# A change to a kernel

A Trainium2 kernel in raw Bass for eight cores. Each change is traced through the code before it is run; then its result is given, and at the end why.

## The inputs

From the reference program:

~~~python
kernel_name = 'mk_sandwich_d1_jaxref_1024_f1374e'
def setup_inputs(seed: int = 0):
    np.random.seed(seed)
    _w = jnp.asarray
    def _L0_attn_setup():
        import math
        import jax, jax.numpy as jnp
        import numpy as np
        D_MODEL = 1024
        N_HEADS = 16
        D_K = D_MODEL // N_HEADS
        EPS = 1e-06
        def _kernel_feats(data, P):
            norm = 1.0 / math.sqrt(math.sqrt(D_K))
            proj = jnp.einsum('bhnd,fd->bhnf', data * norm, P)
            return jax.nn.relu(proj) + 1e-06
        key = jax.random.key(seed)
        ks = jax.random.split(key, 10)
        B, N = (4, 8192)
        s = 1.0 / math.sqrt(D_MODEL)
        inp = {'x': jax.random.normal(ks[0], (B, N, D_MODEL), jnp.float32), 'Wq': jax.random.normal(ks[1], (D_MODEL, D_MODEL), jnp.float32) * s, 'bq': jnp.zeros((D_MODEL,), jnp.float32), 'Wk': jax.random.normal(ks[2], (D_MODEL, D_MODEL), jnp.float32) * s, 'bk': jnp.zeros((D_MODEL,), jnp.float32), 'Wv': jax.random.normal(ks[3], (D_MODEL, D_MODEL), jnp.float32) * s, 'bv': jnp.zeros((D_MODEL,), jnp.float32), 'Wo': jax.random.normal(ks[4], (D_MODEL, D_MODEL), jnp.float32) * s, 'bo': jnp.zeros((D_MODEL,), jnp.float32), 'P': jax.random.normal(ks[5], (D_K, D_K), jnp.float32)}
        return inp
    _L0_attn_in = _L0_attn_setup()
    def _L0_ffn_setup():
        import jax, jax.numpy as jnp
        import numpy as np
        MANT_BITS = 8
        _PWL_X = jnp.linspace(-4.0, 4.0, 33, dtype=jnp.float32)
        _PWL_Y = 0.5 * _PWL_X * (1.0 + jax.lax.erf(_PWL_X / jnp.sqrt(jnp.float32(2.0))))
        def float2fix(x, mantissa_bits):
            s = jnp.float32(2.0 ** mantissa_bits)
            q = jnp.round(x * s) / s
            return x + jax.lax.stop_gradient(q - x)
        def pwlin_gelu_basic(x, mantissa_bits_in, mantissa_bits_out):
            xq = float2fix(x, mantissa_bits_in)
            y = jnp.interp(xq, _PWL_X, _PWL_Y)
            y = jnp.where(xq > 4.0, xq, jnp.where(xq < -4.0, jnp.float32(0.0), y))
            return float2fix(y, mantissa_bits_out)
        key = jax.random.key(seed)
        k_x, k_w1, k_b1, k_w2, k_b2 = jax.random.split(key, 5)
        dim, ff_dim = (1024, 4096)
        B, S = (32, 512)
        sc1 = 1.0 / np.sqrt(dim)
        sc2 = 1.0 / np.sqrt(ff_dim)
        return {'x': jax.random.normal(k_x, (B, S, dim), dtype=jnp.float32), 'w1': jax.random.uniform(k_w1, (dim, ff_dim), jnp.float32, -sc1, sc1), 'b1': jax.random.uniform(k_b1, (ff_dim,), jnp.float32, -sc1, sc1), 'w2': jax.random.uniform(k_w2, (ff_dim, dim), jnp.float32, -sc2, sc2), 'b2': jax.random.uniform(k_b2, (dim,), jnp.float32, -sc2, sc2)}
    _L0_ffn_in = _L0_ffn_setup()
    _d = {
        "L0_attn_x": _L0_attn_in["x"],
        "L0_attn_Wq": _L0_attn_in["Wq"],
        "L0_attn_bq": _L0_attn_in["bq"],
        "L0_attn_Wk": _L0_attn_in["Wk"],
        "L0_attn_bk": _L0_attn_in["bk"],
        "L0_attn_Wv": _L0_attn_in["Wv"],
        "L0_attn_bv": _L0_attn_in["bv"],
        "L0_attn_Wo": _L0_attn_in["Wo"],
        "L0_attn_bo": _L0_attn_in["bo"],
        "L0_attn_P": _L0_attn_in["P"],
        "L0_ffn_w1": _L0_ffn_in["w1"],
        "L0_ffn_b1": _L0_ffn_in["b1"],
        "L0_ffn_w2": _L0_ffn_in["w2"],
        "L0_ffn_b2": _L0_ffn_in["b2"],
    }
    _x0 = _d["L0_attn_x"]
    _d["L0_attn_x"] = jax.random.normal(jax.random.fold_in(jax.random.key(seed), 1), (32, 2048, 1024), dtype=_x0.dtype)
    del _x0
    return _d
~~~

## The kernel

This version passes the check below. Parts that the changes do not touch are left out, as marked.

~~~python
import contextlib
import numpy as np
import ml_dtypes
import concourse.bass as bass
import concourse.mybir as mybir
from concourse.bass_utils import run_bass_kernel_spmd
F32 = mybir.dt.float32
BF16 = mybir.dt.bfloat16
I32 = mybir.dt.int32
AF = mybir.ActivationFunctionType
ALU = mybir.AluOpType
BFNP = ml_dtypes.bfloat16
AX = mybir.AxisListType.X
B, N, D, H, DK, FF = 32, 2048, 1024, 16, 64, 4096
NCORES = 8
BCORE = B // NCORES
NT = BCORE * N // 128
NBLK = NT // 2
NQ = 8
# ... lines 20 to 26 stand in the diff
MAGIC = 49152.0
def build_program():
    nc = bass.Bass("TRN2", target_bir_lowering=False)
    def inp(name, shape, dt=F32):
        return nc.dram_tensor(name, shape, dt, kind="ExternalInput").ap()
    xin = inp("xin", [BCORE, N, D])
    wq_n = inp("wq_n", [D, D])
    wk_n = inp("wk_n", [D, D])
    wv_t = inp("wv_t", [D, D])
# ... lines 36 to 47 left out
    yout = nc.dram_tensor("yout", [BCORE, N, D], F32, kind="ExternalOutput").ap()
    qscr = nc.dram_tensor("qscr", [NBLK, 256, D], BF16).ap()
    mscr = nc.dram_tensor("mscr", [BCORE, 128, 8 * D], BF16).ap()
# ... lines 51 to 55 left out
    with es:
        sems = {}
        def sem(name):
            if name not in sems:
                sems[name] = es.enter_context(nc.semaphore("s_" + name))
            return sems[name]
        base = 16512
        KB = 1024
        def sb(name, kb, cols, dt):
            off = base + int(kb * KB)
            return nc.alloc_sbuf_tensor_at(name, [128, cols], dt, offset=off, align_bytes=32)[:]
# ... lines 67 to 76 left out
        wv = sb("wv", 80, 8 * D, BF16)
        stk = sb("stk", 96, 8 * D, BF16)
        wqp = sb("wqp", 96, 8 * D, BF16)
        wo = sb("wo", 112, 8 * D, BF16)
        xr = [sb(f"xr{i}", k, D, F32) for i, k in enumerate((128, 132, 136, 140, 156, 160))]
        xn = [sb(f"xn{i}", 144 + 2 * i, D, BF16) for i in range(2)]
        xnT = [sb(f"xnT{i}", k, D, BF16).rearrange("p (c j) -> p c j", j=128)
               for i, k in enumerate((158, 152, 154, *range(0, 28, 2), 172.25, 148, 150, 156))]
# ... lines 85 to 93 stand in the diff
        kvs = sb("kvs", 190.25, 8 * 129, F32).rearrange("p (c j) -> p c j", j=129)
        kvb = sb("kvb", 194.5, D, BF16).rearrange("p (c j) -> p c j", j=128)
        kvT = sb("kvT", 196.5, D, BF16)
        ksbc = sb("ksbc", 198.5, D, BF16)
        mst = [sb(f"mst{i}", 200.5 + 2 * i, D, BF16) for i in range(2)]
        mskb = sb("mskb", 205, 128, BF16)
        pbb = sb("pbb", 205.25, 128, BF16)
        pbf = sb("pbf", 205.5, 128, F32)
# ... lines 102 to 105 left out
        qc = sb("qc", 207.375, 16, F32)
        den = [sb(f"den{i}", 207.4375 + i / 16, 16, F32) for i in range(2)]
        rden = [sb(f"rden{i}", 207.5625 + i / 16, 16, F32) for i in range(2)]
        msb = sb("msb", 64, 8 * D, BF16)
        w2r = [sb(f"w2r{i}", k, 2 * D, BF16) for i, k in enumerate((80, 84, 88, 92, 190.25, 104))]
        rr = [sb(f"rr{i}", 96 + 4 * i, D, F32) for i in range(2)]
        y0b = [sb(f"y0b{i}", 112 + 4 * i, D, F32) for i in range(2)]
        y1b = sb("y1b", 120, D, F32)
        kbuf = [sb(f"kbuf{i}", k, D, I32) for i, k in enumerate((124, 200.5))]
        jbi = sb("jbi", 148, D, I32)
        jbf = jbi.bitcast(F32)
        segb = sb("segb", 168.25, D, I32)
        qf = [sb(f"qf{i}", k, 8 * 256, BF16).rearrange("p (c j) -> p c j", j=256)
# ... lines 119 to 124 stand in the diff
        bot = sb("bot", 152, D, F32)
        b2t = sb("b2t", 194.5, D, F32)
        idb = sb("idb", 204.5, 128, BF16)
        one = sb("one", 204.75, 128, BF16)
        mv = sb("mv", 206, 2 * NT, F32)
        rsA = sb("rsA", 206.5, NT, F32)
        st = sb("st", 206.75, 96, F32)
        b1s = sb("b1s", 207.125, 32, F32)
# ... lines 133 to 136 left out
        bk = [es.enter_context(nc.psum_tensor(f"bk{i}", [128, 512], F32)) for i in range(8)]
        bk = [b[:] for b in bk]
        psT = bk[4].bitcast(BF16)
        FB = [bk[2], bk[3]]
        HB = [bk[6], bk[7]]
        ACC = [bk[0], bk[1], bk[4], bk[5]]
# ... lines 143 to 148 left out
        def m_stored(s, c):
            return 16 * (4 * s + c // 2 + 1)
        def m_evicted(s, c, hf):
            if s == BCORE - 1:
                return sem("me_s"), 24 + 2 * c + hf + 1
            return sem("me_v" if hf else "me_s"), 8 * s + c + 1
        def q_banks(r):
            if r < TAIL or r % 2:
# ... lines 157 to 169 stand in the diff
        @block.tensor
        def _(pe):
            def transpose_x(t):
                pe.wait_ge(sem("xn"), t + 1)
                if t:
                    pe.wait_ge(sem("te"), t)
                for c in range(8):
                    i = pe.transpose(psT[:, c * 128:c * 128 + 128],
                                     in_=xn[t % 2][:, c * 128:c * 128 + 128], identity=idb)
                i.then_inc(sem("tp"), 1)
            def fold_k(n):
# ... lines 181 to 189 left out
                for c in range(4):
                    o = (hf * 4 + c) * D + d * 128
                    i = pe.matmul(bk[n % 4][:, c * 128:c * 128 + 128], lhsT=stk[:, o:o + 128], rhs=pbb,
                                  start=(c == 0), stop=(c == 3))
                i.then_inc(sem("foldmm"), 1)
            def fold_q(n):
# ... lines 196 to 201 left out
                for c in range(4):
                    o = (hf * 4 + c) * D + d * 128
                    i = pe.matmul(bk[4][:, c * 128:c * 128 + 128], lhsT=stq[:, o:o + 128], rhs=pbb,
                                  start=(c == 0), stop=(c == 3))
                i.then_inc(sem("foldqmm"), 1)
            def k_proj(t):
                for hf in range(2):
# ... lines 209 to 216 left out
                    if t >= 18:
                        pe.wait_ge(sem("qe"), 2 * (t - 18) + hf + 1)
                    elif t:
                        pe.wait_ge(sem("ka"), 2 * (t - 1) + hf + 1)
                    for d in range(8):
                        i = pe.matmul(bk[hf], lhsT=xnT[t % 21][:, d, :],
# ... lines 223 to 225 left out
            def v_proj(t):
                for hf in range(2):
# ... lines 228 to 232 left out
                    elif t == 0:
                        pass
                    elif s >= 0 and u == 1:
                        pe.wait_ge(sem("kso"), 2 * s + hf + 1)
                    elif s >= 0 and 5 <= u < 13:
# ... lines 238 to 240 left out
                    for d in range(8):
                        i = pe.matmul(bk[2 + hf], lhsT=xnT[t % 21][:, d, :],
# ... lines 243 to 245 left out
            def q_proj(r):
                if r == 0:
                    pe.wait_ge(sem("foldQ"), 16)
                for hf in range(2):
                    pe.wait_ge(sem("qseed"), 2 * r + hf + 1)
                    for d in range(8):
                        i = pe.matmul(bk[q_banks(r)[hf]], lhsT=xnT[r % 21][:, d, :],
                                      rhs=wqp[:, d * D + hf * 512:d * D + hf * 512 + 512],
                                      start=False, stop=(d == 7), skip_group_check=True)
                    i.then_inc(sem("qmm"), 1)
            def kv_acc(t):
# ... lines 257 to 264 left out
                for c in range(8):
                    b = bk[5 + c // 3]
# ... lines 267 to 270 left out
                i.then_inc(sem("kvmm"), 1)
            def ksum_bc(s, t):
                if s < BCORE - 1:
                    pe.wait_ge(sem("ve"), 2 * t + 2)
                pe.wait_ge(sem("dg"), s + 1)
                for hf in range(2):
                    pe.matmul(bk[(2 if s < BCORE - 1 else 4) + hf], lhsT=one,
                              rhs=kvb[:, 4 * hf:4 * hf + 4, :], start=True, stop=True).then_inc(sem("ksmm"), 1)
            def kv_transpose(s):
                pe.wait_ge(sem("mk"), s + 1)
                if s == BCORE - 1:
                    pe.wait_ge(sem("kso"), 2 * BCORE)
                if s:
                    pe.wait_ge(sem("kvT"), s)
                else:
                    pe.wait_ge(sem("te"), 8)
                for c in range(8):
                    i = pe.transpose(psT[:, c * 128:c * 128 + 128], in_=kvb[:, c, :], identity=idb)
                i.then_inc(sem("kvtmm"), 1)
            def m_mm(s, c, t):
                for hf in range(2):
                    if c == 0 and hf == 0:
                        pe.wait_ge(sem("kvT"), s + 1)
                        if s == 0:
                            pe.wait_ge(sem("cw"), 24)
                    if s < BCORE - 1:
                        pe.wait_ge(sem("ve"), 2 * t + hf + 1)
                    elif c:
                        pe.wait_ge(*m_evicted(s, c - 1, hf))
                    i = pe.matmul(bk[(2 if s < BCORE - 1 else 4) + hf], lhsT=kvT[:, c * 128:c * 128 + 128],
                                  rhs=wo[:, c * D + hf * 512:c * D + hf * 512 + 512], start=True, stop=True)
                    i.then_inc(sem("mmm"), 1)
# ... lines 303 to 315 left out
            def w1_mm(g, a):
# ... lines 317 to 323 left out
                if g == 0:
                    pe.wait_ge(sem("qe"), 2 * (NT - 4) + a + 1)
# ... lines 326 to 353 left out
            for x, b0, rdy, done in ((bkx, 5, "bkx", "bkmm"), (bqx, 0, "bqx", "bqmm")):
                pe.wait_ge(sem(rdy), 1)
                for c in range(8):
                    i = pe.matmul(bk[b0 + c // 4][:, (c % 4) * 128:(c % 4) * 128 + 128],
# ... lines 358 to 367 left out
            for t in range(1, NT + 17):
# ... lines 369 to 386 left out
                if (u == 1 and 0 <= s < BCORE - 1) or t == NT:
# ... lines 388 to 415 left out
        def _(v):
            def cast_w(k, dst, src, landed):
                a = slice(2 * k * D, (2 * k + 1) * D)
# ... lines 419 to 426 left out
            def apply(t):
                if 2 <= t < 10:
                    v.wait_ge(sem("tp"), t - 1)
                elif t >= 10:
                    v.wait_ge(sem(f"t{t % 2}"), 16 * ((t - 10) // 2 + 1))
                v.wait_ge(sem("mv"), t + 1)
                v.tensor_scalar(out=xn[t % 2], in0=xr[t % 4], scalar1=mv[:, 2 * t:2 * t + 1],
                                scalar2=rsA[:, t:t + 1], op0=ALU.subtract, op1=ALU.mult)._wait_ge(
                    sem("rs"), t + 1).then_inc(sem("xn"), 1)
            def evac(t):
                v.tensor_copy(out=xnT[t], in_=chunks(psT, 8))._wait_ge(
                    sem("tp"), t + 1).then_inc(sem("te"), 1)
            def fold_out(n, dst):
                hf, d = divmod(n % 16, 8)
                v.tensor_copy(out=dst[:, d * D + hf * 512:d * D + hf * 512 + 512], in_=bk[n % 4])._wait_ge(
                    sem("foldmm"), n + 1).then_inc(sem("foldV"), 1)
            def k_add(t, hf):
                if t >= 2 and hf == 0:
                    v.wait_ge(sem("kvmm"), t - 1)
                if t == 0:
                    v.wait_ge(sem("bkb"), hf + 1)
                v.tensor_tensor(out=kf[t % 2][:, hf * 512:hf * 512 + 512], in0=bk[hf],
                                in1=bkb[:, hf * 512:hf * 512 + 512], op=ALU.add)._wait_ge(
                    sem("kmm"), 2 * t + hf + 1).then_inc(sem("ka"), 1)
            def k_floor(t):
                v.tensor_scalar(out=kf[t % 2], in0=kf[t % 2], scalar1=EPS_ATT, scalar2=None,
                                op0=ALU.max)._wait_ge(sem("ka"), 2 * t + 2).then_inc(sem("kf"), 1)
            def ksum_diag(s):
                if s:
                    v.wait_ge(sem("kvtmm"), s)
                v.tensor_tensor(out=kvb, in0=idb.unsqueeze(1).to_broadcast([128, 8, 128]),
                                in1=kvs[:, :, 128:129].to_broadcast([128, 8, 128]), op=ALU.mult)._wait_ge(
                    sem("kve"), 3 * s + 3).then_inc(sem("dg"), 1)
            def ksum_out(s):
                if s:
# ... lines 462 to 468 stand in the diff
                    v.wait_ge(sem("dadd"), 16 * s)
                v.reduce_sum(out=qc, in_=ksbc.rearrange("p (h j) -> p h j", h=16), axis=AX)._wait_ge(
# ... lines 471 to 495 stand in the diff
                    v.wait_ge(sem("qc"), 2 * (r // 16) + 2)
                v.tensor_tensor(out=d, in0=d, in1=qc, op=ALU.add)._wait_ge(
                    sem("dsum"), r + 1).then_inc(sem("dadd"), 1)
                v.reciprocal(out=i, in_=d)._wait_ge(sem("dadd"), r + 1).then_inc(sem("drec"), 1)
# ... lines 500 to 509 stand in the diff
                    v.wait_ge(sem("c4"), 16)
                v.wait_ge(sem("ksmm"), 2 * s + 2)
                for c in range(8):
                    i = v.scalar_tensor_tensor(out=kvb[:, c, :], in0=bvb[:, c * 128:c * 128 + 128],
                                               scalar=kvs[:, c, 128:129], in1=kvs[:, c, 0:128],
                                               op0=ALU.mult, op1=ALU.add)
                i.then_inc(sem("kvb"), 1)
                v.tensor_tensor(out=kvb, in0=kvb, in1=mskb.unsqueeze(1).to_broadcast([128, 8, 128]),
                                op=ALU.mult)._wait_ge(sem("kvb"), s + 1).then_inc(sem("mk"), 1)
            def kv_t_out(s):
                if s:
                    v.wait_ge(sem("mmm"), 16 * s)
                v.tensor_copy(out=kvT, in_=psT)._wait_ge(sem("kvtmm"), s + 1).then_inc(sem("kvT"), 1)
            def m_out(s, c):
# ... lines 524 to 526 left out
                v.tensor_copy(out=mst[c % 2][:, 512:1024], in_=bk[3])._wait_ge(
                    sem("mmm"), 2 * n + 2).then_inc(sem("me_v"), 1)
            def centre_wo(c):
# ... lines 530 to 532 left out
                v.reduce_sum(out=m, in_=a, axis=AX).then_inc(sem("cw"), 1)
                v.tensor_scalar(out=m, in0=m, scalar1=-1.0 / D, scalar2=None, op0=ALU.mult)._wait_ge(
                    sem("cw"), 3 * c + 1).then_inc(sem("cw"), 1)
                v.tensor_scalar(out=wo[:, c * D:c * D + D], in0=a, scalar1=m, scalar2=None,
                                op0=ALU.add)._wait_ge(sem("cw"), 3 * c + 2).then_inc(sem("cw"), 1)
            def centre_bo():
                m = col(90)
                v.reduce_sum(out=m, in_=bot, axis=AX)._wait_ge(sem("bo"), 16).then_inc(sem("cb"), 1)
                v.tensor_scalar(out=m, in0=m, scalar1=-1.0 / D, scalar2=None, op0=ALU.mult)._wait_ge(
                    sem("cb"), 1).then_inc(sem("cb"), 1)
                v.tensor_scalar(out=bot, in0=bot, scalar1=m, scalar2=None, op0=ALU.add)._wait_ge(
                    sem("cb"), 2).then_inc(sem("cb"), 1)
            def x2_add(J, s2):
                m = 2 * J + s2
                v.wait_ge(sem(f"x{m % 6}"), x_landed(m))
                for hf in range(2):
                    a = xr[m % 6][:, hf * 512:hf * 512 + 512]
                    v.scalar_tensor_tensor(out=a, in0=FB[hf], scalar=col(50 + 5 * s2), in1=a,
                                           op0=ALU.mult, op1=ALU.add)._wait_ge(
                        sem("or"), 3 * m + 3).then_inc(sem("xres"), 1)
            def x2_norm(J, s2):
                m = 2 * J + s2
                v.wait_ge(sem(f"t{1 - s2}" if m else "t0"), 464 + 16 * ((m - 1) // 2))
                v.tensor_scalar(out=xn2, in0=xr[m % 6], scalar1=mv[:, 2 * m:2 * m + 1],
                                scalar2=col(60 + 5 * s2), op0=ALU.subtract, op1=ALU.mult)._wait_ge(
# ... lines 558 to 566 left out
            def gelu_p(g):
                v.wait_ge(sem("j"), g + 1)
                v.tensor_tensor(out=jbf, in0=jbi, in1=y1b, op=ALU.mult)._wait_ge(
                    sem("d"), g + 1).then_inc(sem("p"), 1)
            def gelu_z(g):
                v.scalar_tensor_tensor(out=jbf, in0=jbf, scalar=1.0 / 64.0, in1=y0b[g % 2], op0=ALU.mult,
                                       op1=ALU.add)._wait_ge(sem("p"), g + 1).then_inc(sem("z"), 1)
            def gelu_y(g):
                if g >= 3:
                    v.wait_ge(sem("w2mm"), w2_read(g - 3))
                v.tensor_scalar(out=yb[g % 3], in0=jbf, scalar1=MAGIC, scalar2=MAGIC, op0=ALU.add,
                                op1=ALU.subtract)._wait_ge(sem("z"), g + 1).then_inc(sem("y"), 1)
            def drain(j, n):
# ... lines 580 to 584 left out
                v.scalar_tensor_tensor(out=rr[s2][:, hf * 512:hf * 512 + 512], in0=ACC[n], scalar=MAGIC,
                                       in1=c_mag.to_broadcast([128, 512]), op0=ALU.add, op1=ALU.subtract,
                                       accum_out=col(28 + 9 * s2 + hf)).then_inc(sem("dr"), 1)
            def y_add(j, s2):
                m = 2 * j + s2
                v.tensor_tensor(out=rr[s2], in0=rr[s2], in1=xr[m % 6], op=ALU.add)._wait_ge(
                    sem("nrm"), m + 1).then_inc(sem("add"), 1)
            def y_norm_last():
                m = NT - 2
                v.tensor_scalar(out=rr[0], in0=rr[0], scalar1=col(35), scalar2=col(36), op0=ALU.mult,
                                op1=ALU.add)._wait_ge(sem("fr"), 7 * m + 7).then_inc(sem("nrm"), 1)
            def y_add_last(hf):
                a = slice(hf * 512, hf * 512 + 512)
                v.tensor_tensor(out=rr[1][:, a], in0=rr[1][:, a], in1=xr[(NT - 1) % 6][:, a],
                                op=ALU.add)._wait_ge(sem("nrm"), NT + hf).then_inc(sem("add"), 1)
# ... lines 600 to 605 left out
            v.tensor_scalar(out=pbf, in0=pbf, scalar1=CNORM, scalar2=None,
                            op0=ALU.mult).then_inc(sem("pbf"), 1)
            v.tensor_copy(out=bkx.rearrange("p (c j) -> p c j", c=8),
                          in_=bkn.unsqueeze(2).to_broadcast([128, 8, 128])).then_inc(sem("bkx"), 1)
            v.tensor_copy(out=bqx.rearrange("p (c j) -> p c j", c=8),
                          in_=bqn.unsqueeze(2).to_broadcast([128, 8, 128])).then_inc(sem("bqx"), 1)
            v.tensor_copy(out=pbb, in_=pbf)._wait_ge(sem("pbf"), 1).then_inc(sem("pbb"), 1)
            for hf in range(2):
                v.tensor_scalar(out=bkb[:, hf * 512:hf * 512 + 512], in0=bk[5 + hf], scalar1=EPS_ATT,
                                scalar2=None, op0=ALU.add)._wait_ge(sem("bkmm"), 1).then_inc(sem("bkb"), 1)
# ... lines 616 to 634 left out
            k_add(1, 1)
            cast_w(2, wv, wvf, "lv2")
            cast_w(3, wv, wvf, "lv3")
            k_floor(0)
            k_floor(1)
            stats(2)
            stats(3)
            apply(2)
# ... lines 643 to 649 stand in the diff
                    ksum_out(s)
# ... lines 651 to 656 stand in the diff
                    x2_norm(0, 0)
                if t == NT + 10:
# ... lines 659 to 671 stand in the diff
                if 1 < t < NT:
                    k_add(t, 1)
                    k_floor(t)
                if u == 1 and 0 <= s < BCORE - 1:
                    ksum_diag(s)
                if 0 <= s < BCORE - 1 and u == 3:
                    kv_mask(s)
                if 0 <= s < BCORE - 1 and u == 4:
                    kv_t_out(s)
                if t == 3:
                    v.wait_ge(sem("c1"), 32)
                    v.tensor_scalar(out=b1s, in0=b1s, scalar1=256.0, scalar2=None,
                                    op0=ALU.mult).then_inc(sem("b1s"), 1)
# ... lines 685 to 690 left out
                if 0 <= s < BCORE - 1 and 5 <= u < 13:
# ... lines 692 to 696 left out
            for g in range(NG + LAG):
# ... lines 698 to 705 left out
                    gelu_p(g - 1)
                if front and i == 5:
                    x2_norm(J, 0)
                    x2_add(J, 1)
                if front and i == 6:
                    x2_norm(J, 1)
                if j and i in (5, 6):
                    y_add(j - 1, i - 5)
# ... lines 714 to 724 stand in the diff
            y_norm_last()
            y_add(NBLK - 1, 0)
            for hf in range(2):
                y_add_last(hf)
        @block.scalar
        def _(a):
            def cast_w(k, dst, src, landed):
                b = slice((2 * k + 1) * D, (2 * k + 2) * D)
                a.copy(out=dst[:, b], in_=src[:, b])._wait_ge(sem(landed), 16).then_inc(sem("castS"), 1)
            def fold_k_out(n):
                hf, d = divmod(n, 8)
                a.copy(out=wkp[:, d * D + hf * 512:d * D + hf * 512 + 512], in_=bk[n % 4])._wait_ge(
                    sem("foldmm"), n + 1).then_inc(sem("foldS"), 1)
            def fold_q_out(n):
                hf, d = divmod(n, 8)
                a.copy(out=wqp[:, d * D + hf * 512:d * D + hf * 512 + 512], in_=bk[4])._wait_ge(
                    sem("foldqmm"), n + 1).then_inc(sem("foldQ"), 1)
            def v_out(t):
                for hf in range(2):
                    if t >= 2 and hf == 0:
                        a.wait_ge(sem("kvmm"), t - 1)
                    a.copy(out=vt[t % 2][:, hf * 4:hf * 4 + 4, 0:128], in_=chunks(bk[2 + hf]))._wait_ge(
                        sem("vmm"), 2 * t + hf + 1).then_inc(sem("ve"), 1)
            def q_seed(r):
                t = r + 17
                for hf in range(2):
                    if t < NT:
                        a.wait_ge(sem("ka"), 2 * t + hf + 1)
                    elif r == TAIL - 1:
                        a.wait_ge(sem("qe"), 2 * (r - 1) + hf + 1)
                    elif r == TAIL:
                        a.wait_ge(sem("kve"), 3 * BCORE)
                    elif r == NT - 2:
                        a.wait_ge(sem("me_s"), 40)
                    else:
                        a.wait_ge(sem("qe"), 2 * (r - 2) + hf + 1)
                    a.copy(out=bk[q_banks(r)[hf]],
                           in_=bqb[:, hf * 512:hf * 512 + 512]).then_inc(sem("qseed"), 1)
            def q_out(r):
# ... lines 764 to 778 stand in the diff
            def kv_out(s):
                if s:
                    a.wait_ge(sem("mk"), s)
                for i, n in enumerate((3, 3, 2)):
# ... lines 783 to 799 stand in the diff
                if n >= 2:
                    a.wait_ge(sem(f"m{c % 2}"), 16 * (n // 2))
                for hf in range(2 if last else 1):
                    a.copy(out=mst[c % 2][:, hf * 512:hf * 512 + 512], in_=bk[(4 if last else 2) + hf])._wait_ge(
                        sem("mmm"), 2 * n + hf + 1).then_inc(sem("me_s"), 1)
            def o_seed(J, s2):
                for hf in range(2):
                    if J == 0 and s2 == 0:
                        a.wait_ge(sem("ve"), 2 * NT)
                        a.wait_ge(sem("cb"), 3)
                    elif s2 == 0:
# ... lines 811 to 813 left out
                    a.copy(out=FB[hf], in_=bot[:, hf * 512:hf * 512 + 512]).then_inc(sem("oseed"), 1)
            def acc_seed(j, n):
                hf = n % 2
                if j == 0:
                    if n == 0:
                        a.wait_ge(sem("b2"), 16)
                        a.wait_ge(sem("me_s"), 40)
                        a.wait_ge(sem("qe"), 2 * NT)
                else:
                    a.wait_ge(sem("dr"), 4 * (j - 1) + n + 1)
                a.copy(out=ACC[n], in_=b2t[:, hf * 512:hf * 512 + 512]).then_inc(sem("aseed"), 1)
            def o_square(J, s2):
# ... lines 826 to 830 left out
                elif J == 1:
                    a.wait_ge(sem("sq2"), 2)
                elif J:
# ... lines 834 to 852 left out
            def y_square(j, s2):
# ... lines 854 to 856 left out
                elif s2 and j < NBLK - 2:
# ... lines 858 to 895 left out
            def gelu_seg(g):
                if g == 0:
                    a.wait_ge(sem("qn"), TAIL)
# ... lines 899 to 912 left out
            for hf in range(2):
                a.copy(out=bqb[:, hf * 512:hf * 512 + 512], in_=bk[hf])._wait_ge(
# ... lines 915 to 925 left out
            for t in range(1, NT + 15):
# ... lines 927 to 931 left out
                    q_seed(t - 17)
                if 7 <= t < 15:
                    fold_q_out(2 * (t - 7))
                if t < NT:
                    v_out(t)
                if 7 <= t < 15:
                    fold_q_out(2 * (t - 7) + 1)
                if t == NT:
# ... lines 940 to 949 stand in the diff
                    o_square(0, 1)
                if t == NT + 10:
                    x2_square(0, 1)
                if t >= 17:
                    q_out(t - 17)
                if t - 17 in (48, 52, 56, 58):
                    load_w1((48, 52, 56, 58).index(t - 17))
                if 0 <= s < BCORE - 1 and u == 0:
# ... lines 958 to 1007 left out
        def _(p):
            def rstd(t):
                ve = col(24 + t % 4)
                p.tensor_scalar(out=ve, in0=mv[:, 2 * t + 1:2 * t + 2], scalar1=1.0, scalar2=EPS_LN,
                                op0=ALU.mult, op1=ALU.add)._wait_ge(sem("mv"), t + 1).then_inc(sem("ve1"), 1)
                p.tensor_tensor(out=rsA[:, t:t + 1], in0=ve, in1=c_half, op=ALU.pow)._wait_ge(
                    sem("ve1"), t + 1).then_inc(sem("rs"), 1)
            def o_rstd(J, s2):
# ... lines 1016 to 1019 left out
                p.tensor_tensor(out=col(o + 2), in0=col(o), in1=col(o + 1), op=ALU.add)._wait_ge(
                    sem("sq"), m + 1).then_inc(sem("or"), 1)
                p.tensor_scalar(out=col(o + 3), in0=col(o + 2), scalar1=1.0 / D, scalar2=EPS_LN, op0=ALU.mult,
                                op1=ALU.add)._wait_ge(sem("or"), 3 * m + 1).then_inc(sem("or"), 1)
                p.tensor_tensor(out=col(o + 4), in0=col(o + 3), in1=c_half, op=ALU.pow)._wait_ge(
                    sem("or"), 3 * m + 2).then_inc(sem("or"), 1)
            def x2_rstd(J, s2):
# ... lines 1027 to 1031 left out
                p.tensor_tensor(out=col(o + 1), in0=mean, in1=mean, op=ALU.mult).then_inc(sem("r2"), 1)
                p.tensor_scalar(out=col(o + 2), in0=col(o), scalar1=1.0 / D, scalar2=EPS_LN, op0=ALU.mult,
                                op1=ALU.add)._wait_ge(sem("sq2"), m + 1).then_inc(sem("r2"), 1)
# ... lines 1035 to 1038 left out
            def y_rstd(j, s2):
# ... lines 1040 to 1043 left out
                p.tensor_tensor(out=col(o + 3), in0=col(o), in1=col(o + 1), op=ALU.add)._wait_ge(
                    sem("dr"), 2 * m + 2).then_inc(sem("fr"), 1)
                p.tensor_scalar(out=col(o + 4), in0=col(o + 3), scalar1=-1.0 / D, scalar2=0.0, op0=ALU.mult,
                                op1=ALU.add)._wait_ge(sem("fr"), 7 * m + 1).then_inc(sem("fr"), 1)
                p.tensor_tensor(out=col(o + 5), in0=col(o + 4), in1=col(o + 4), op=ALU.mult)._wait_ge(
                    sem("fr"), 7 * m + 2).then_inc(sem("fr"), 1)
                p.tensor_scalar(out=col(o + 6), in0=col(o + 2), scalar1=1.0 / D, scalar2=EPS_LN, op0=ALU.mult,
                                op1=ALU.add)._wait_ge(sem("sq3"), m + 1).then_inc(sem("fr"), 1)
                p.tensor_tensor(out=col(o + 6), in0=col(o + 6), in1=col(o + 5), op=ALU.subtract)._wait_ge(
                    sem("fr"), 7 * m + 4).then_inc(sem("fr"), 1)
                p.tensor_tensor(out=col(o + 7), in0=col(o + 6), in1=c_half, op=ALU.pow)._wait_ge(
# ... lines 1055 to 1068 stand in the diff
                r = (i + 4) % 8 * 128
                p.dma_start(out=dst[:, k * D:k * D + D],
                            in_=w1_d[r:r + 128, k * D:k * D + D]).then_inc(sem("gw1" if i < 4 else "gw1s"), 16)
            def cast_w2(n):
                p.dma_start(out=w2scr[:, n * D:n * D + D],
                            in_=w2_d[n * 128:n * 128 + 128, :]).then_inc(sem("gw2"), 16)
            p.wait_ge(sem("vinit"), 5)
            for t in range(5):
                rstd(t)
# ... lines 1078 to 1081 left out
                            in_=rows(wq_n)[:, 2 * k:2 * k + 2, :]).then_inc(sem("gwq"), 16)
            for t in range(1, NT):
                if t + 4 < NT:
                    rstd(t + 4)
                if t == 16:
                    p.wait_ge(sem("foldqmm"), 16)
                    p.wait_ge(sem("cw"), 24)
                if 12 <= t < 60 and t % 3 < 2:
                    cast_w2((t - 12) // 3 * 2 + t % 3)
# ... lines 1091 to 1098 stand in the diff
                    x2_rstd(0, 0)
                if t == NT + 9:
                    o_rstd(0, 1)
                if t == NT + 10:
                    x2_rstd(0, 1)
            for g in range(NG):
                j, i = divmod(g, NQ)
                J = j + 1
# ... lines 1107 to 1118 left out
        def _(y):
            def load_w(name, k, dst, src):
                y.dma_start(out=chunks(dst, 8)[:, 2 * k:2 * k + 2, :],
                            in_=rows(src)[:, 2 * k:2 * k + 2, :]).then_inc(sem(f"{name}{k}"), 16)
            def load_x(t):
                if t >= 4:
                    y.wait_ge(sem("xn"), t - 3)
                y.dma_start(out=xr[t % 4], in_=xtile[t]).then_inc(sem(f"x{t % 4}"), 16)
            def transpose_x(t):
                if t >= 21:
                    y.wait_ge(sem("qmm"), 2 * (t - 21) + 2)
# ... lines 1130 to 1138 stand in the diff
                y.dma_start(out=mscr[s, :, c * D:c * D + D], in_=mst[c % 2]).then_inc(sem(f"m{c % 2}"), 16)
            def load_q(J):
                if J >= 2:
# ... lines 1142 to 1159 stand in the diff
            def load_m(s, k):
                a = slice(2 * k * D, 2 * k * D + 2 * D)
                if s:
                    y.wait_ge(sem("omm"), 4 * (8 * s - 1) + 4)
                else:
                    y.wait_ge(sem("kmm"), 2 * NT)
                for c in (2 * k, 2 * k + 1):
                    y.wait_ge(sem(f"m{c % 2}"), m_stored(s, c))
                y.dma_start(out=msb[:, a], in_=mscr[s][:, a]).then_inc(sem(f"msb{k}"), 16)
            def load_w2(n):
                o = (n % 16) * 2 * D
                if n == 0:
# ... lines 1172 to 1178 stand in the diff
                    y.wait_ge(sem("w2mm"), w2_read((n - 6) // 2))
                y.dma_start(out=w2r[n % 6], in_=w2scr[:, o:o + 2 * D]).then_inc(sem(f"w{n % 6}"), 16)
            def y_store(j, s2):
                m = 2 * j + s2
                y.wait_ge(sem("add"), m + 1)
                y.dma_start(out=ytile[m], in_=rr[s2]).then_inc(sem(f"o{s2}"), 16)
            for out, src in ((pbf, pbd_d), (idb, idb_d), (bqn, bq_d), (bkn, bk_d)):
                y.dma_start(out=out, in_=src).then_inc(sem("c0"), 16)
# ... lines 1187 to 1200 left out
            for t in range(1, NT + 18):
# ... lines 1202 to 1207 left out
                if t in (3, 4, 6, 8):
                    k = (3, 4, 6, 8).index(t)
# ... lines 1210 to 1217 left out
                if t == NT - 2:
                    y.wait_ge(sem("qmm"), 90)
                    y.dma_start(out=bot, in_=bo_d.to_broadcast([128, D])).then_inc(sem("bo"), 16)
# ... lines 1221 to 1242 left out
                if t == NT + 13:
                    y.wait_ge(sem("mmm"), 64)
                    y.dma_start(out=b2t, in_=b2_d.to_broadcast([128, D])).then_inc(sem("b2"), 16)
# ... lines 1246 to 1249 left out
            for g in range(NG + LAG):
# ... lines 1251 to 1255 left out
                    load_x2(2 * J + 2)
                    load_x2(2 * J + 3)
                if front and i in (5, 6):
                    s2 = i - 5
                    if J >= 2:
                        y.wait_ge(sem("w1mm"), 16 * (J - 1))
                    y.wait_ge(sem("xa"), 2 * J + s2 + 1)
                    y.dma_start_transpose(out=xnF[J % 2][:, :, s2 * 128:s2 * 128 + 128],
# ... lines 1264 to 1269 stand in the diff
                    load_m(J // 8, 3)
                if g >= LAG:
                    for n in (2 * q + 6, 2 * q + 7):
                        if n < 16 * NBLK:
                            load_w2(n)
                if front and i == 5 and J + 1 < NBLK:
                    load_q(J + 1)
            y_store(NBLK - 1, 0)
            for hf in range(2):
                b = slice(hf * 512, hf * 512 + 512)
                y.wait_ge(sem("add"), NT + hf)
# ... lines 1281 to 1284 left out
def _host_inputs(inputs):
# ... lines 1286 to 1311 left out
    return [dict(common, xin=x[i * BCORE:(i + 1) * BCORE]) for i in range(NCORES)]
def kernel(**inputs):
# ... lines 1314 to 1316 left out
    return np.concatenate([np.asarray(r["yout"]) for r in res.results], axis=0)
~~~

## The check

Each version is built for the chip and then run in the instruction-level simulator with its race detector on. The run must end, and the outputs must be finite and agree with the reference within bounds. A version can fail by a data race, a semaphore race, a deadlock, NaN or inf, wrong values, a read of memory that it has not written, or a refusal by the build. The simulator fills memory that was never written with NaN and refuses most reads of bytes that still belong to an earlier tile.

## Change 1, to the kernel above

~~~diff
--- before.py
+++ after.py
@@ -20,7 +20,7 @@
 LAG = 3
 NG = NBLK * NQ
 TAIL = NT - 16
-ON_POOL = range(TAIL, NT - 7, 2)
+LATE = 4
 CNORM = float(DK ** -0.25)
 EPS_LN = 1e-5
 EPS_ATT = 1e-6
@@ -85,9 +85,9 @@
         kf = [sb(f"kf{i}", 160 + 2 * i, D, BF16) for i in range(2)]
         vt = [sb(f"vt{i}", 164 + 2080 * i / KB, 8 * 130, BF16).rearrange("p (c j) -> p c j", j=130)
               for i in range(2)]
-        qr = [sb(f"qr{i}", k, D, BF16) for i, k in enumerate((168.25, 170.25, 136, 138))]
-        prod = [sb(f"prod{i}", k, D, F32) for i, k in enumerate((28, 160, 190.25))]
-        qn = [sb(f"qn{i}", k, D, BF16) for i, k in enumerate((174.25, 176.25, 140, 142))]
+        qr = [sb(f"qr{i}", k, D, BF16) for i, k in enumerate((168.25, 170.25, 136, 138, 140, 142))]
+        prod = sb("prod", 28, D, F32)
+        qn = [sb(f"qn{i}", 174.25 + 2 * i, D, BF16) for i in range(2)]
         bkb = sb("bkb", 178.25, D, F32)
         bvb = sb("bvb", 182.25, D, F32)
         bqb = sb("bqb", 186.25, D, F32)
@@ -119,6 +119,8 @@
               for i, k in enumerate((164, 174.25))]
         xnF = [sb(f"xnF{i}", k, 8 * 256, BF16).rearrange("p (c j) -> p c j", j=256)
                for i, k in enumerate((178.25, 186.25))]
+        qx = sb("qx", 108, D, BF16)
+        px = sb("px", 110, 512, F32)
         xn2 = sb("xn2", 144, D, BF16)
         junk = sb("junk", 146, D, BF16)
         yb = [sb(f"yb{i}", k, D, BF16) for i, k in enumerate((172.25, 182.25, 184.25))]
@@ -157,13 +159,7 @@
                 return (0, 1)
             return (6, 7) if r < NT - 2 else (4, 5)
         def q_feat(r):
-            return qr[r % 2 + (2 if r >= TAIL else 0)]
-        def q_scaled(r):
-            return qn[r % 2 + (2 if r >= TAIL else 0)]
-        def q_prod(r):
-            if r >= TAIL and r % 2 == 0:
-                return prod[1]
-            return prod[2 if r >= NT - 7 else 0]
+            return qr[r % 2 if r < TAIL else 2 + r % 4]
         def x_turned(t):
             return sem(f"t{t % 2}"), 16 * ((t - 8) // 2 + 1)
         block = es.enter_context(nc.Block())
@@ -462,7 +458,8 @@
                     v.wait_ge(sem("prod"), 16 * s)
                     v.wait_ge(sem("dsum"), 16 * s)
                 for hf in range(2):
-                    v.tensor_copy(out=ksbc[:, hf * 512:hf * 512 + 512], in_=bk[2 + hf])._wait_ge(
+                    v.tensor_copy(out=ksbc[:, hf * 512:hf * 512 + 512],
+                                  in_=bk[(2 if s < BCORE - 1 else 4) + hf])._wait_ge(
                         sem("ksmm"), 2 * s + hf + 1).then_inc(sem("kso"), 1)
             def ksum_eps(s):
                 if s:
@@ -471,25 +468,17 @@
                     sem("kso"), 2 * s + 2).then_inc(sem("qc"), 1)
                 v.tensor_scalar(out=qc, in0=qc, scalar1=EPS_ATT, scalar2=EPS_ATT, op0=ALU.mult,
                                 op1=ALU.add)._wait_ge(sem("qc"), 2 * s + 1).then_inc(sem("qc"), 1)
-            def q_product(r):
+            def q_den(r):
                 if r:
-                    v.wait_ge(sem("dsum"), r - 1 if r >= TAIL else r)
+                    v.wait_ge(sem("dsum"), r)
                 if r % 16 == 0:
                     v.wait_ge(sem("kso"), 2 * (r // 16) + 2)
-                if r == NT - 7:
-                    v.wait_ge(sem("mk"), BCORE)
-                v.tensor_tensor(out=q_prod(r), in0=q_feat(r), in1=ksbc, op=ALU.mult)._wait_ge(
+                v.tensor_tensor(out=prod, in0=q_feat(r), in1=ksbc, op=ALU.mult)._wait_ge(
                     sem("qe"), 2 * r + 2).then_inc(sem("prod"), 1)
-            def q_den(r):
-                if r in ON_POOL:
-                    ready = sem("prodG"), ON_POOL.index(r) + 1
-                else:
-                    q_product(r)
-                    ready = sem("prod"), r + 1 - sum(k < r for k in ON_POOL)
                 if r >= 2:
                     v.wait_ge(sem("drec"), r - 1)
-                v.reduce_sum(out=den[r % 2], in_=q_prod(r).rearrange("p (h j) -> p h j", h=16), axis=AX)._wait_ge(
-                    *ready).then_inc(sem("dsum"), 1)
+                v.reduce_sum(out=den[r % 2], in_=prod.rearrange("p (h j) -> p h j", h=16),
+                             axis=AX)._wait_ge(sem("prod"), r + 1).then_inc(sem("dsum"), 1)
             def q_norm(r):
                 d, i = den[r % 2], rden[r % 2]
                 if r % 16 == 0:
@@ -500,10 +489,32 @@
                 if r >= 2:
                     v.wait_ge(sem(f"q{r % 2}"), 16 * (r // 2))
                 heads = "p (h j) -> p h j"
-                v.scalar_tensor_tensor(out=q_scaled(r).rearrange(heads, h=16),
+                v.scalar_tensor_tensor(out=qn[r % 2].rearrange(heads, h=16),
                                        in0=q_feat(r).rearrange(heads, h=16), scalar=EPS_ATT,
                                        in1=i.unsqueeze(2).to_broadcast([128, 16, 64]), op0=ALU.add,
                                        op1=ALU.mult)._wait_ge(sem("drec"), r + 1).then_inc(sem("qn"), 1)
+            def late_den(k, hf):
+                a = slice(hf * 512, hf * 512 + 512)
+                if hf == 0:
+                    v.wait_ge(sem("ql"), 16 * k + 16)
+                    v.wait_ge(sem("kso"), 2 * BCORE)
+                    v.wait_ge(sem("qn" if k == 0 else "qz"), TAIL if k == 0 else k)
+                else:
+                    v.wait_ge(sem("ld"), 6 * k + 2)
+                v.tensor_tensor(out=px, in0=qx[:, a], in1=ksbc[:, a], op=ALU.mult).then_inc(sem("ld"), 1)
+                v.reduce_sum(out=den[0][:, 8 * hf:8 * hf + 8], in_=px.rearrange("p (h j) -> p h j", h=8),
+                             axis=AX)._wait_ge(sem("ld"), 6 * k + 2 * hf + 1).then_inc(sem("ld"), 1)
+            def late_norm(k):
+                d, i = den[0], rden[0]
+                if k == 0:
+                    v.wait_ge(sem("qc"), 2 * BCORE)
+                v.tensor_tensor(out=d, in0=d, in1=qc, op=ALU.add)._wait_ge(
+                    sem("ld"), 6 * k + 4).then_inc(sem("ld"), 1)
+                v.reciprocal(out=i, in_=d)._wait_ge(sem("ld"), 6 * k + 5).then_inc(sem("ld"), 1)
+                heads = qx.rearrange("p (h j) -> p h j", h=16)
+                v.scalar_tensor_tensor(out=heads, in0=heads, scalar=EPS_ATT,
+                                       in1=i.unsqueeze(2).to_broadcast([128, 16, 64]), op0=ALU.add,
+                                       op1=ALU.mult)._wait_ge(sem("ld"), 6 * k + 6).then_inc(sem("qz"), 1)
             def kv_mask(s):
                 if s == 0:
                     v.wait_ge(sem("c1"), 32)
@@ -643,7 +654,7 @@
             apply(3)
             evac(2)
             stats(4)
-            for t in range(1, NT + 16):
+            for t in range(1, NT + 12):
                 s, u = divmod(t, 16)
                 s -= 1
                 if u == 2 and 0 <= s < BCORE - 1:
@@ -651,6 +662,8 @@
                     ksum_eps(s)
                 if t == NT + 2:
                     kv_mask(s)
+                if t == NT + 4:
+                    kv_t_out(s)
                 if t == NT + 7:
                     x2_add(0, 0)
                 if t == NT + 8:
@@ -659,13 +672,15 @@
                     x2_add(0, 1)
                 if t == NT + 11:
                     x2_norm(0, 1)
-                if t >= 18:
+                if 18 <= t < TAIL + 18:
                     q_den(t - 18)
                 if t == NT:
                     ksum_diag(s)
+                if t == NT + 1:
+                    ksum_out(s)
                 if 1 < t < NT:
                     k_add(t, 0)
-                if t >= 18:
+                if 18 <= t < TAIL + 18:
                     q_norm(t - 18)
                 if t == NT + 1:
                     ksum_eps(s)
@@ -714,11 +729,12 @@
                 if 1 <= g <= NG:
                     gelu_z(g - 1)
                     gelu_y(g - 1)
-                if 1 <= g <= 2:
-                    q_den(NT - 3 + g)
-                    q_norm(NT - 3 + g)
                 if g < NG:
                     gelu_j(g)
+                if LATE <= j < LATE + 16 and i < 2:
+                    late_den(j - LATE, i)
+                if LATE <= j < LATE + 16 and i == 3:
+                    late_norm(j - LATE)
                 if g >= LAG and q % NQ == NQ - 1:
                     for n in range(4):
                         drain(q // NQ, n)
@@ -764,15 +780,17 @@
                 for hf in range(2):
                     if r == TAIL:
                         a.wait_ge(sem("xn"), NT)
-                    if r >= 2 and hf == 0:
+                    if 2 <= r < TAIL and hf == 0:
                         a.wait_ge(sem("qn"), r - 1)
+                    elif r >= TAIL + 4 and hf == 0:
+                        a.wait_ge(sem(f"qb{r % 4}"), 16 * ((r - 4 - TAIL) // 4 + 1))
                     a.activation(out=q_feat(r)[:, hf * 512:hf * 512 + 512], in_=bk[q_banks(r)[hf]],
                                  func=AF.Relu)._wait_ge(sem("qmm"), 2 * r + hf + 1).then_inc(sem("qe"), 1)
             def load_w1(i):
                 if i == 0:
                     a.wait_ge(sem("gw1s"), 256)
                 if i == 3:
-                    a.wait_ge(sem("dsum"), NT - 8)
+                    a.wait_ge(sem("dsum"), TAIL)
                 a.wait_ge(sem("qmm"), 2 * min(48 + 4 * i, 58) + 2)
                 a.dma_start(out=w1[:, i * FF:i * FF + FF],
                             in_=w1scr[:, i * FF:i * FF + FF]).then_inc(sem("w1l"), 16)
@@ -783,17 +801,6 @@
                     a.copy(out=kvs[:, 3 * i:3 * i + n, :],
                            in_=bk[5 + i][:, 0:129 * n].rearrange("p (c j) -> p c j", j=129))._wait_ge(
                         sem("kvmm"), 16 * s + 16).then_inc(sem("kve"), 1)
-            def ksum_out_last():
-                s = BCORE - 1
-                a.wait_ge(sem("prod"), 16 * s)
-                a.wait_ge(sem("qc"), 2 * s)
-                for hf in range(2):
-                    a.copy(out=ksbc[:, hf * 512:hf * 512 + 512], in_=bk[4 + hf])._wait_ge(
-                        sem("ksmm"), 2 * s + hf + 1).then_inc(sem("kso"), 1)
-            def kv_t_out_last():
-                s = BCORE - 1
-                a.wait_ge(sem("mmm"), 16 * s)
-                a.copy(out=kvT, in_=psT)._wait_ge(sem("kvtmm"), s + 1).then_inc(sem("kvT"), 1)
             def m_out(s, c):
                 n = 8 * s + c
                 last = s == BCORE - 1
@@ -940,10 +947,6 @@
                     kv_out(s)
                 if t >= NT:
                     q_seed(t - 16)
-                if t == NT + 1:
-                    ksum_out_last()
-                if t == NT + 4:
-                    kv_t_out_last()
                 if t == NT + 6:
                     o_square(0, 0)
                 if t == NT + 9:
@@ -1055,14 +1058,6 @@
                     sem("fr"), 7 * m + 5).then_inc(sem("fr"), 1)
                 p.tensor_tensor(out=col(o + 8), in0=col(o + 4), in1=col(o + 7), op=ALU.mult)._wait_ge(
                     sem("fr"), 7 * m + 6).then_inc(sem("fr"), 1)
-            def q_product(r):
-                if r == TAIL:
-                    p.wait_ge(sem("kvmm"), NT)
-                    p.wait_ge(sem("kso"), 2 * BCORE)
-                else:
-                    p.wait_ge(sem("dsum"), r - 1)
-                p.tensor_tensor(out=q_prod(r), in0=q_feat(r), in1=ksbc, op=ALU.mult)._wait_ge(
-                    sem("qe"), 2 * r + 2).then_inc(sem("prodG"), 1)
             def cast_w1(n):
                 i, k = divmod(n, 4)
                 dst = w1[:, 4 * FF + i * FF:] if i < 4 else w1scr[:, (i - 4) * FF:]
@@ -1091,8 +1086,6 @@
                 if 16 <= t < 63 and (t - 16) % 3 < 2:
                     cast_w1((t - 16) // 3 * 2 + (t - 16) % 3)
             for t in range(NT, NT + 11):
-                if t - 18 in ON_POOL:
-                    q_product(t - 18)
                 if t == NT + 6:
                     o_rstd(0, 0)
                 if t == NT + 7:
@@ -1130,9 +1123,26 @@
                 y.wait_ge(sem("xn"), t + 1)
                 y.dma_start_transpose(out=xnT[t % 21], in_=xn[t % 2]).then_inc(x_turned(t)[0], 16)
             def q_store(r):
-                y.wait_ge(sem("qn"), r + 1)
+                if r < TAIL:
+                    y.wait_ge(sem("qn"), r + 1)
+                else:
+                    y.wait_ge(sem("qe"), 2 * r + 2)
                 y.dma_start(out=qscr[r // 2, r % 2 * 128:r % 2 * 128 + 128, :],
-                            in_=q_scaled(r)).then_inc(sem(f"q{r % 2}"), 16)
+                            in_=qn[r % 2] if r < TAIL else q_feat(r)).then_inc(
+                                sem(f"q{r % 2}" if r < TAIL else f"qb{r % 4}"), 16)
+            def late_load(k):
+                r = TAIL + k
+                if k:
+                    y.wait_ge(sem("qs"), 16 * k)
+                else:
+                    y.wait_ge(sem("qmm"), 2 * NT)
+                    for b in range(4):
+                        y.wait_ge(sem(f"qb{b}"), 64)
+                y.dma_start(out=qx, in_=qscr[r // 2, r % 2 * 128:r % 2 * 128 + 128, :]).then_inc(sem("ql"), 16)
+            def late_store(k):
+                r = TAIL + k
+                y.wait_ge(sem("qz"), k + 1)
+                y.dma_start(out=qscr[r // 2, r % 2 * 128:r % 2 * 128 + 128, :], in_=qx).then_inc(sem("qs"), 16)
             def m_store(s, c):
                 for hf in range(2):
                     y.wait_ge(*m_evicted(s, c, hf))
@@ -1142,18 +1152,21 @@
                     y.wait_ge(sem("omm"), 4 * (J - 2) + 4)
                 elif J == 0:
                     y.wait_ge(sem("kvmm"), NT)
-                for k in range(2):
-                    y.wait_ge(sem(f"q{k}"), 16 * (TAIL // 2) if J == 1 else 16 * (J + 1))
+                if J >= TAIL // 2:
+                    y.wait_ge(sem("qs"), 256)
+                else:
+                    for k in range(2):
+                        y.wait_ge(sem(f"q{k}"), 16 * (TAIL // 2) if J == 1 else 16 * (J + 1))
                 y.dma_start_transpose(out=qf[J % 2], in_=qscr[J]).then_inc(sem(f"f{J % 2}"), 16)
             def load_x2(m):
                 if m >= 6:
                     y.wait_ge(sem("add"), m - 5)
                 elif m >= 4:
                     y.wait_ge(sem("qmm"), 128)
-                    y.wait_ge(sem("dsum"), NT)
+                    y.wait_ge(sem("kvmm"), NT)
                 elif m >= 2:
-                    y.wait_ge(sem("q0"), 512)
-                    y.wait_ge(sem("q1"), 512)
+                    for b in range(4):
+                        y.wait_ge(sem(f"qb{b}"), 64)
                 else:
                     y.wait_ge(sem("xn"), NT)
                 y.dma_start(out=xr[m % 6], in_=xtile[m]).then_inc(sem(f"x{m % 6}"), 16)
@@ -1172,7 +1185,7 @@
                     y.wait_ge(sem("gw2"), 512)
                     y.wait_ge(sem("vmm"), 2 * NT)
                 elif n == 4:
-                    y.wait_ge(sem("dsum"), NT)
+                    y.wait_ge(sem("mk"), BCORE)
                 elif n == 5:
                     y.wait_ge(sem("qmm"), 2 * NT)
                 if n >= 6:
@@ -1264,6 +1277,10 @@
                                           in_=xn2).then_inc(sem(f"t{s2}"), 16)
                 if j and i in (5, 6):
                     y_store(j - 1, i - 5)
+                if LATE <= j < LATE + 16 and i == 4:
+                    late_store(j - LATE)
+                if LATE <= j + 1 < LATE + 16 and i == 7:
+                    late_load(j + 1 - LATE)
                 if i >= 5 and (J + 1) % 8 == 0 and J + 1 < NBLK:
                     load_m((J + 1) // 8, i - 5)
                 if i == 0 and J % 8 == 0 and J < NBLK:
~~~

### Trace

Step 1. The diff in order.
- `ON_POOL` goes and `LATE = 4` comes. NT = 64, TAIL = 48, NBLK = 32, NG = 256.
- `qr` has six slots (168.25, 170.25, 136, 138, 140, 142 KB), `prod` one (28 KB), `qn` two (174.25, 176.25 KB).
- New `qx` (108 KB, 2 KB) and `px` (110 KB, 2 KB).
- `q_feat` picks `2 + r % 4` for r >= 48.
- `ksum_out` and `kv_t_out` for s = 3 move from scalar to vector, at t = 65 and 68.
- `q_den` and `q_norm` stop at r = 47; the vector loop ends at t = 75.
- New `late_den`, `late_norm`, `late_load` and `late_store`, with semaphores `ld`, `qz`, `ql`, `qs`.
- `q_out`, `q_store`, `load_w1`, `load_q`, `load_x2` and `load_w2` change waits; `qb0..3` are new. The Pool product is removed.

Step 2. Does any new address overlap live data? `wqp` covers 96–112 KB, `rr` covers 96–104 KB, `w2r[5]` covers 104–108 KB. `qx` at 108–110 and `px` at 110–112 meet only `wqp` and `stk`. The last reader of `wqp` is `q_proj(63)`. `late_load(0)` has `y.wait_ge(sem("qmm"), 2 * NT)` = 128, so `qx` is free. `px` is first written after `ql` 16, which follows that wait. Buffers in the left-out declarations cannot be checked.

Step 3. `qr[2..5]` lie on `xr[2]` and `xr[3]` (136–144 KB). `q_out(48)` waits `xn` 64, so every `apply` has read them. r = 52 reuses `qr[2]` and waits `qb0` 16*((52-4-48)//4+1) = 16, the store of r = 48. r = 63 waits `qb3` 16*(11//4+1) = 48, the third store in that slot (r = 59). Correct. Each slot stores four times, total 64, which is what `load_x2(2)` and `load_x2(3)` wait for before overwriting `xr[2]` and `xr[3]`. Two stores on one `qb` are never in flight together, because `q_store(r+4)` needs `qe` from a `q_out` that waited for the earlier store.

Step 4. Can scalar waiting on `qb` create a cycle? `q_out(r)` needs store r-4. The old `q_out(r)` waited `qn` r-1, meaning `q_norm(r-2)`, and that waited store r-4. The dependence on the sync queue is the same, with a vector link removed. `q_store` now needs only `qe`. No new edge runs backwards.

Step 5. `ksum_out(3)` on vector: it waits `prod` 48 and `dsum` 48. At t = 65 `q_den(47)` is issued earlier in the same trip, so both arrive. It waits `ksmm` 7 and 8 from `ksum_bc(3)`, which needs `dg` 4 from `ksum_diag` at t = 64. The banks are 4 and 5, matching `2 if s < BCORE - 1 else 4` on the tensor side. `ksum_eps(3)` comes after `q_norm(47)` in that trip, so `dadd` 48 is reached. `kv_transpose(3)` writes bank 4 only after `kso` 8.

`kv_t_out(3)` at t = 68 waits `mmm` 48 and `kvtmm` 4; `mk` 4 comes from vector at t = 66. `m_mm(3, 0)` waits `kvT` 4 before writing banks 4 and 5, so no read collides.

Step 6. Late counts. Per k, `ld` goes 6k+1 (product), +2 (sum), +3, +4, +5 (add), +6 (reciprocal). Waits: first sum 6k+1, second product 6k+2, second sum 6k+3, add 6k+4, reciprocal 6k+5, scale 6k+6. For k = 15 these run from 91 to 96. The VectorE page of the Trainium skill warns that the DRAIN does not make a same-engine read-after-write safe; every such pair here has its wait. The next k waits `qz` k before touching `px`, `den[0]` and, later, `rden[0]`. For k = 0 `qn` 48 closes the last ordinary use of `den[0]`.

Step 7. DRAM order. `late_load(0)` waits all `qb` at 64, so all raw rows have landed. `late_store(k)` waits `qz` k+1; `late_load(k+1)` waits `qs` 16*(k+1). One DMA at a time on each of `ql` and `qs`, so no count is filled by another. `load_q(24..31)` waits `qs` 256 = 16 stores. `load_q(23)` needs `q0`, `q1` at 384 = 24 stores each, exactly r < 48.

Step 8. Deadlock in the main loop. `late_load(0)` is at j = 3, i = 7; vector uses it at j = 4, i = 0. `late_norm` is at i = 3, sync's `late_store` at i = 4, and the next load at i = 7. The last store is at j = 19. `load_q(24)` is issued at j = 22, i = 5 (J = 23). Sync at i = 7 has earlier waited only for vector work up to i = 6, so vector at the next i = 0 is not awaited by its own supplier.

Step 9. The removed vector waits once held more than `prod`. Vector no longer sees `qe` for r >= 48 before the g loop. `jbi` at 148–152 KB lies on `xnT[18]` and `xnT[19]`, read by `q_proj(60)` and `q_proj(61)`; is its first write ordered? The body of `gelu_j` is left out. Its input comes from `w1_mm(0)`, which waits `qe` 2*60+a+1, and scalar's `q_out(61)` at t = 78 precedes the scalar loop over g. The TensorE page states that MATMULs complete in program order, so a completion after those projections covers their reads. `yb[0]` on `xnT[17]` (r = 59) is behind `d` in the same way.

`xnF[1]` on `bqb` needs `q_seed(63)` finished. Its transpose waits `xa` 3; `x2_add(1, 0)` before that waits for `load_x2(2)`, hence all `qb`, hence `qmm` and `qseed` of r = 63.

Step 10. Relaxed loads. `load_x2(4)` and `load_x2(5)` cover 156–164 KB: `xnT[20]`, `xnT[0]` and `kf`. `qmm` 128 and `kvmm` 64 cover those; `prod[1]` is gone. `load_w2(4)` at 190.25 KB covers `kvs`, whose last reader `kv_mask(3)` signals `mk` 4. `load_w1(3)` covers 24–32 KB with `prod` at 28; `dsum` 48 is the last sum. `segb` on `qr[0]` and `qr[1]` waits `qn` 48, which is still reachable.

Step 11. Values and operands. All of r = 48..63 belong to batch 3, so the final `ksbc` and `qc` are the right ones. The formula is `(q + EPS_ATT) / (sum(q*ksbc) + qc)` as before, with bf16 features and fp32 sums. All late operands are in SBUF on 128 partitions with matching shapes; the in-place scale uses identical addresses.

Step 12. Weighing. No printed line gives a fault. Left-out lines that still wait for `qn` or `dsum` above 48, or that reuse 108–112 KB or `ksbc`, remain the doubt. The riskiest new access is the write of `qx` over `wqp`, closed by `y.wait_ge(sem("qmm"), 2 * NT)`; next is `jbi` over `xnT`, closed through `w1_mm` order. The forecast is a pass.

Verdict before the run: it passes the check (chance of passing: 82 in 100).

### Result

The version passed the check. It also gave the right result on a Trainium2 chip.

## Why change 1 passed

A near version failed with a semaphore race:

~~~text
SemaphoreRace: Activation (I-24796) waits for semaphore $193 s_q0 >= 400, which can be met by SP (I-30930) (incremented it to 368), SP (I-30958) (incremented it to 384), SP (I-30962) (incremented it to 400) and also by SP (I-30930) (incremented it to 368), SP (I-30962) (incremented it to 400), SP (I-30970) (incremented it to 416): on hardware the wait may pass after either.
~~~

From that version to this one:

~~~diff
--- before.py
+++ after.py
@@ -784,5 +784,5 @@
                         a.wait_ge(sem("qn"), r - 1)
                     elif r >= TAIL + 4 and hf == 0:
-                        a.wait_ge(sem(f"q{r % 2}"), 16 * ((r - 4) // 2 + 1))
+                        a.wait_ge(sem(f"qb{r % 4}"), 16 * ((r - 4 - TAIL) // 4 + 1))
                     a.activation(out=q_feat(r)[:, hf * 512:hf * 512 + 512], in_=bk[q_banks(r)[hf]],
                                  func=AF.Relu)._wait_ge(sem("qmm"), 2 * r + hf + 1).then_inc(sem("qe"), 1)
@@ -1129,5 +1129,6 @@
                     y.wait_ge(sem("qe"), 2 * r + 2)
                 y.dma_start(out=qscr[r // 2, r % 2 * 128:r % 2 * 128 + 128, :],
-                            in_=qn[r % 2] if r < TAIL else q_feat(r)).then_inc(sem(f"q{r % 2}"), 16)
+                            in_=qn[r % 2] if r < TAIL else q_feat(r)).then_inc(
+                                sem(f"q{r % 2}" if r < TAIL else f"qb{r % 4}"), 16)
             def late_load(k):
                 r = TAIL + k
@@ -1136,6 +1137,6 @@
                 else:
                     y.wait_ge(sem("qmm"), 2 * NT)
-                    y.wait_ge(sem("q0"), 512)
-                    y.wait_ge(sem("q1"), 512)
+                    for b in range(4):
+                        y.wait_ge(sem(f"qb{b}"), 64)
                 y.dma_start(out=qx, in_=qscr[r // 2, r % 2 * 128:r % 2 * 128 + 128, :]).then_inc(sem("ql"), 16)
             def late_store(k):
@@ -1154,6 +1155,7 @@
                 if J >= TAIL // 2:
                     y.wait_ge(sem("qs"), 256)
-                for k in range(2):
-                    y.wait_ge(sem(f"q{k}"), 16 * (TAIL // 2) if J == 1 else 16 * (J + 1))
+                else:
+                    for k in range(2):
+                        y.wait_ge(sem(f"q{k}"), 16 * (TAIL // 2) if J == 1 else 16 * (J + 1))
                 y.dma_start_transpose(out=qf[J % 2], in_=qscr[J]).then_inc(sem(f"f{J % 2}"), 16)
             def load_x2(m):
@@ -1164,6 +1166,6 @@
                     y.wait_ge(sem("kvmm"), NT)
                 elif m >= 2:
-                    y.wait_ge(sem("q0"), 512)
-                    y.wait_ge(sem("q1"), 512)
+                    for b in range(4):
+                        y.wait_ge(sem(f"qb{b}"), 64)
                 else:
                     y.wait_ge(sem("xn"), NT)
~~~

The easiest place to break is the reuse of a raw feature slot: `q_out(r)` overwrites `q_feat(r)` only when the store of r-4 has read it. `q_store(r)` for r >= 48 now waits only `qe`, so stores of one parity, such as r = 48 and r = 50, can be in flight together.

In the near version both counted on `q0`, as did r = 46, whose store no printed line orders before theirs. At r = 52 its wait was 16*((52-4)//2+1) = 400, the number in the message. The 25 stores counted there end at r = 48. The message's second set leaves out I-30958 (384) and takes in I-30970 (416): at 16 a store, in order of r, that is r = 46 missing and r = 50 present. The message states the rule: the wait can be met by different increments. The DMA page agrees, asking for one semaphore per in-flight slot.

Here `sem(f"q{r % 2}" if r < TAIL else f"qb{r % 4}")` gives each of `qr[2..5]` its own count, and r = 52 waits `qb0` >= 16. Store r+4 needs a `qe` that follows the wait for store r, so one `qb` never has two stores open. `q0` and `q1` stop at 384, ordered by `v.wait_ge(sem(f"q{r % 2}"), 16 * (r // 2))` before each `qn`. `late_load(0)`, `load_x2(2)` and `load_x2(3)` wait for all four `qb` at 64, and `load_q` from J = 24 on waits for `qs` at 256.

The trace in hindsight. Step 3 decided it: it recounted the `qb` waits (16 for r = 52, 48 for r = 63, total 64) and said why two stores on one `qb` never overlap. Steps 6 and 7 close the late pass and the split at 384. Step 12 ranked the `qx` write as riskiest, whereas the near run points to the slot reuse that step 3 had closed.

Parts of step 8 (what the sync queue had waited for), step 9 (`gelu_j`) and step 10 (`w1` at 24–32 KB) rested on left-out lines. The pass settles for the simulator that no left-out wait asks for an unreachable `qn` or `dsum`, and that no race on 108–112 KB or `ksbc` was reported. The right result on the chip was reported separately.

To carry over. When a buffer ring is deepened so that several DMA stores can be open at once, check that, on the semaphore of each slot's reuse wait, every store that the wait does not count is ordered after the wait or after the stores that it counts, and that later waits on the old semaphores still have reachable totals.
